# A change to a kernel

A Trainium2 kernel in raw Bass for eight cores. Each change is traced through the code before it is run; then its result is given, and at the end why.

## The inputs

From the reference program:

~~~python
kernel_name = 'mk_prb_d1_jaxref_1024_d9d627'
~~~

The reference program's inputs, by name, type and shape, before any split over the cores:

~~~text
L0_attn_x: float32 [16, 2048, 1024]
L0_attn_Wqkv: float32 [1024, 3072]
L0_attn_bqkv: float32 [3072]
L0_attn_Wproj: float32 [1024, 1024]
L0_attn_bproj: float32 [1024]
L0_attn_mapping: int32 [4096]
L0_ffn_w_gate: float32 [2816, 1024]
L0_ffn_w_up: float32 [2816, 1024]
L0_ffn_w_down: float32 [1024, 2816]
~~~

## The kernel

This version passes the check below. Parts that the changes do not touch are left out, as marked.

~~~python
import numpy as np
import ml_dtypes
import concourse.bass as bass
import concourse.mybir as mybir
from concourse.bass_utils import run_bass_kernel_spmd
from concourse.bass_core_rust import IndirectOffsetOnAxis
from contextlib import ExitStack
F32 = mybir.dt.float32
BF16 = mybir.dt.bfloat16
FP16 = mybir.dt.float16
I32 = mybir.dt.int32
U16 = mybir.dt.uint16
# ... lines 13 to 16 left out
SEQ = 2048
D = 1024
NT = SEQ // 128
NSEQ = 2
NTT = NSEQ * NT
# ... lines 22 to 24 left out
FI = 2816
NKC = D // 128
NIC = FI // 128
SCALE = 0.125
NSEG = 8
PB = [9, 9, 4]
OFFB = [0, 9, 18]
HU = 128 * PB[0]
NB = HU // 16
FD = 128 * OFFB[2]
# ... lines 35 to 50 left out
CHUNKS = []
# ... lines 52 to 57 left out
NCH = len(CHUNKS)
NWD = 3 * NKC
NPRO = 11
CHUNK_END = [min(NCH, NPRO + ((j + 1) * (NCH - NPRO) + 27) // (NTT - 4)) for j in range(NTT)]
LATE = [(k, r) for r in range(OFFB[2], NIC) for k in ("g", "u")] + [("d", r) for r in range(0, NKC, 2)]
NLATE = len(LATE)
LATE_AT = [2 + 3 * c for c in range(NLATE)]
NSHORT = 20
def unit_order():
    units, n, held = [], 0, list(range(NSHORT))
    for t in range(NTT):
        units += [(t, p, n, False) for p in range(2 if t < NSHORT else 3)]
        n += 1
        if t >= NSHORT:
# ... lines 72 to 76 left out
UNITS = unit_order()
NU = len(UNITS)
NG = UNITS[-1][2] + 1
FIRST_OF = [next(i for i, e in enumerate(UNITS) if e[0] == t) for t in range(NTT)]
LAST_OF = [max(i for i, e in enumerate(UNITS) if e[0] == t and not e[3]) for t in range(NTT)]
G_START = [next(i for i, e in enumerate(UNITS) if e[2] == n) for n in range(NG)]
G_LAST = [max(i for i, e in enumerate(UNITS) if e[2] == n) for n in range(NG)]
G_TILE = [UNITS[i][0] for i in G_LAST]
G_HELD = [UNITS[i][3] for i in G_LAST]
COL = [sum(len(UCH[e[1]]) for e in UNITS[:i]) for i in range(NU + 1)]
HELD_AT = [i for i, e in enumerate(UNITS) if e[3]]
LAG = 4
def slot_chunks(j):
    return list(range(CHUNK_END[j - 1] if j else NPRO, CHUNK_END[j]))
MORE = [("kt", 1, hp) for hp in range(HP)] + [("v", 1, kt, oc) for kt in range(4) for oc in range(2)]
# ... lines 92 to 103 left out
def fill_order():
    order = [("kt", 0, hp) for hp in range(HP)]
    order += [("q", 0, f) for f in range(4)]
    order += [("v", 0, kt, oc) for kt in range(4) for oc in range(2)]
    for j in range(NTT + 2):
        if j >= 2:
            order += [("p", j - 2, oc) for oc in range(2)]
        pair = j // 2 + 1
        if pair < NT:
# ... lines 113 to 122 left out
FILL = fill_order()
# ... lines 124 to 128 left out
    def inc(self, inst, n=1):
        inst.then_inc(self.h, n)
        self.v += n
        return self.v
def build_nc():
    nc = bass.Bass("TRN2", target_bir_lowering=False)
    xin = nc.dram_tensor("xin", [NSEQ * SEQ, D], F32, kind="ExternalInput").ap()
    Wqkv = nc.dram_tensor("Wqkv", [D, I3], F32, kind="ExternalInput").ap()
    Wproj = nc.dram_tensor("Wproj", [D, D], F32, kind="ExternalInput").ap()
    bvp = nc.dram_tensor("bvp", [2, D], F32, kind="ExternalInput").ap()
    bqk = nc.dram_tensor("bqk", [128, 2 * NKC], F32, kind="ExternalInput").ap()
    midx = nc.dram_tensor("midx", [128, 20], I32, kind="ExternalInput").ap()
    mseg = nc.dram_tensor("mseg", [1, 32], I32, kind="ExternalInput").ap()
    mrow = nc.dram_tensor("mrow", [2, D], I32, kind="ExternalInput").ap()
    wg = nc.dram_tensor("wg", [FI, D], F32, kind="ExternalInput").ap()
    wu = nc.dram_tensor("wu", [FI, D], F32, kind="ExternalInput").ap()
    wd = nc.dram_tensor("wd", [D, FI], F32, kind="ExternalInput").ap()
    ident_in = nc.dram_tensor("ident_in", [128, 128], BF16, kind="ExternalInput").ap()
    sel_in = nc.dram_tensor("sel_in", [128, 384], BF16, kind="ExternalInput").ap()
# ... lines 148 to 154 stand in the diff
    vd = [nc.dram_tensor(f"vd{s}", [(NSEG + 1) * 64, VW], BF16, kind="Internal").ap() for s in range(NSEQ)]
    BASE = 16512
    O_W0 = BASE
    O_W1 = O_W0 + 36864
    O_D = O_W1 + 36864
    O_L = O_D + 36864
    O_Q = O_L + 24576
    O_P = O_Q + 16384
    O_R = O_P + 16384
    O_END = 229344
    class Region:
        def __init__(self, start, end):
            self.at, self.end = start, end
        def place(self, name, shape, dt):
            n = 1
            for d in shape[1:]:
                n *= d
# ... lines 172 to 176 left out
    r0 = Region(O_W0, O_W1)
    wgT = [r0.place("wgT0", [128, NKC, HU], BF16)]
    wuT = [r0.place("wuT0", [128, NKC, HU], BF16)]
    r1 = Region(O_W1, O_D)
    wgT.append(r1.place("wgT1", [128, NKC, HU], BF16))
    wuT.append(r1.place("wuT1", [128, NKC, HU], BF16))
    wdT = Region(O_D, O_L).place("wdT", [128, OFFB[2], D], BF16)
# ... lines 184 to 210 left out
    po = [rl.place(f"po{i}", [128, D], F32) for i in range(2)]
# ... lines 212 to 256 left out
    lrow = rq.place("lrow", [128, D], F32)
# ... lines 258 to 268 left out
    pp = [rb.place(f"pp{i}", [128, D], F32) for i in range(2)]
# ... lines 270 to 273 left out
    with ExitStack() as st:
        psb = lambda n, s, d: st.enter_context(nc.psum_tensor(n, s, d))
        mksem = lambda n: Sem(st.enter_context(nc.semaphore(n)))
# ... lines 277 to 282 left out
        psD = [acc[0][:], acc[1][:]]
# ... lines 284 to 286 left out
        ld_ix, ld_sg, ld_c, ld_mr = mksem("ld_ix"), mksem("ld_sg"), mksem("ld_c"), mksem("ld_mr")
        ld_row, ld_wk, ld_wv, ld_wq, ld_wp = [mksem("ld_" + n) for n in ("row", "wk", "wv", "wq", "wp")]
        ix_ok, sg_int, sg_ok, sg_ps, kv_ix = [mksem(n) for n in ("ix_ok", "sg_int", "sg_ok", "sg_ps", "kv_ix")]
        zero_ok, mk_f, mk_ok, vst_ok = [mksem(n) for n in ("zero_ok", "mk_f", "mk_ok", "vst_ok")]
        xk_ld = [mksem(f"xk_ld{i}") for i in range(NKT)]
        xq_ld = [mksem(f"xq_ld{i}") for i in range(4)]
        xg_ld = [mksem(f"xg_ld{i}") for i in range(2)]
        ln_bn, ln_ag, ln_e, ln_p, ln_rs, ln_ap = [mksem("ln_" + n) for n in ("bn", "ag", "e", "p", "rs", "ap")]
        turn_pe, turn_ev = mksem("turn_pe"), mksem("turn_ev")
        fill_pe, fill_ev = mksem("fill_pe"), mksem("fill_ev")
        kt_st = [mksem(f"kt_st{i}") for i in range(2)]
        v_st = [mksem(f"v_st{i}") for i in range(4)]
        z_st = mksem("z_st")
        p_st = [mksem(f"p_st{i}") for i in range(2)]
        k_ld = [mksem(f"k_ld{i}") for i in range(2)]
        v_ld = [mksem(f"v_ld{i}") for i in range(3)]
        s_pe, s_max, s_sub, s_exp = [mksem("s_" + n) for n in ("pe", "max", "sub", "exp")]
        pv_pe, pv_eps, pv_rcp, pv_ev = [mksem("pv_" + n) for n in ("pe", "eps", "rcp", "ev")]
        w_ld = [mksem(f"w_ld{i}") for i in range(3)]
        w_am, w_sc, w_rc, w_v, w_k, w_vh, w_rnd, w_out = [
            mksem("w_" + n) for n in ("am", "sc", "rc", "v", "k", "vh", "rnd", "out")]
# ... lines 308 to 316 stand in the diff
        xqh = [mksem(f"xqh{i}") for i in range(2)]
        l_ld, l_am, l_sc, l_rc, l_v, l_k, l_vh, l_rnd, l_out, l_tr = [
            mksem("l_" + n) for n in ("ld", "am", "sc", "rc", "v", "k", "vh", "rnd", "out", "tr")]
        gate_done, up_done, down_u = mksem("gate_done"), mksem("up_done"), mksem("down_u")
        silu_ev, copy_ev, h_k, h_vh = mksem("silu_ev"), mksem("copy_ev"), mksem("h_k"), mksem("h_vh")
        x_bn, x_ag, x_e, x_p, x_rs, x_n = [mksem("x_" + n) for n in ("bn", "ag", "e", "p", "rs", "n")]
        x_am, x_sc, x_rc, x_v, x_k, x_vh, x_rnd, x_out = [
# ... lines 324 to 334 stand in the diff
                return xgk[e[1] % 4]
            return xgk[4 + e[1]] if e[1] < 4 else xg[e[1] % 2]
        def value_store(seq, kt, oc):
            return 8 * seq + 2 * kt + oc
        v_stored = lambda seq: 16 * 2 * (seq + 1)
# ... lines 340 to 346 stand in the diff
                            z_st.inc(sync.dma_start(out=kd[seq][NSEG * 128:, :], in_=kzero[:]), 16)
                            for oc in range(2):
                                z_st.inc(sync.dma_start(out=vd[seq][NSEG * 64:, 520 * oc:520 * (oc + 1)],
                                                        in_=vst[0][0:64, :, :].rearrange("p h e -> p (h e)")), 16)
                    if c < NCH:
                        kind, r, c0, cw = CHUNKS[c]
                        src = {"d": wd, "g": wg, "u": wu}[kind]
                        if c >= 3:
                            sync.wait_ge(w_k.h, c - 2)
# ... lines 356 to 363 stand in the diff
                            w_tr[b % 2].inc(sync.dma_start(
                                out=wdq_dram[128 * r:128 * (r + 1), c0:c0 + cw],
                                in_=wc[b % 2][:, 0:cw].bitcast(BF16)), 16)
                        else:
                            dst = (wgT if kind == "g" else wuT)[r // PB[0]]
                            if b == NWD:
                                sync.wait_ge(ln_ap.h, NORM[("k", NKT - 1)] + 1)
                                sync.wait_ge(kt_st[0].h, 32)
                                sync.wait_ge(kt_st[1].h, 32)
                                sync.wait_ge(z_st.h, 96)
                            if b == NWD + 2 * PB[0]:
                                sync.wait_ge(fill_pe.h, FILL[("v", 1, 3, 1)] + 1)
                                for i in range(4):
                                    sync.wait_ge(v_st[i].h, v_stored(1))
                            w_tr[b % 2].inc(sync.dma_start_transpose(
                                out=dst[:, :, 128 * (r % PB[0]):128 * (r % PB[0] + 1)],
                                in_=wc[b % 2][:].bitcast(BF16)), 16)
                    if c in (NCH - 1, NCH + 1):
# ... lines 382 to 387 stand in the diff
                        sync.wait_ge(fill_pe.h, FILL[("q", NT - 2, 3)] + 1)
# ... lines 389 to 417 stand in the diff
                        sync.wait_ge(h_out.h, u + 1)
                        if u >= 4:
                            sync.wait_ge(down_u.h, u - 3)
                        hqt[u % 4].inc(sync.dma_start_transpose(
                            out=hqT[u % 4][:, 0:PB[p], :], in_=hc[u % 2][:, 0:128 * PB[p]].bitcast(BF16)), 16)
                    for t in range(2, NTT):
                        if s == FIRST_OF[t - 1]:
                            sync.wait_ge(x_out.h, t + 1)
                            sync.wait_ge(up_done.h, COL[LAST_OF[t - 2] + 1])
                            if t - 2 < NSHORT:
# ... lines 428 to 447 stand in the diff
                                sync.wait_ge(p_st[0].h, 16 * (NTT // 2))
                                sync.wait_ge(p_st[1].h, 16 * (NTT // 2))
                            sync.wait_ge(l_out.h, c + 1)
                            if kind == "d":
                                for i in range(2):
                                    l_tr.inc(sync.dma_start_transpose(
                                        out=wdL[:, :, 128 * (r + i):128 * (r + i + 1)],
                                        in_=lc[:, 512 * i:512 * (i + 1)].bitcast(BF16)), 16)
                            else:
                                l_tr.inc(sync.dma_start_transpose(
                                    out=(wgT if kind == "g" else wuT)[2][:, :, 128 * (r - OFFB[2]):128 * (r - OFFB[2] + 1)],
                                    in_=lc[:].bitcast(BF16)), 16)
                    for t in range(NSHORT):
                        if s == FIRST_OF[t] + 1:
# ... lines 462 to 477 stand in the diff
                            sync.wait_ge(xq_st[t % 2].h, 16 * (t // 2 + 1))
                            if i < 2:
                                sync.wait_ge(l_k.h, NLATE)
                            else:
# ... lines 482 to 489 stand in the diff
                    if e[0] == "k":
                        t = e[1]
                        col = 20 * (t // 4) + 16 + t % 4
                        if t >= 4:
                            pool.wait_ge(ln_ap.h, NORM[("k", t - 4)] + 1)
                        xk_ld[t].inc(pool.indirect_dma_start(
                            xgk[t % 4][:], None, xin[:, :], IndirectOffsetOnAxis(xidx[:, col:col + 1], 0)), 16)
                    else:
                        q = e[1]
                        col = 20 * (q // NT) + q % NT
                        if q >= 6:
                            pool.wait_ge(ln_ap.h, NORM[("q", q - 2)] + 1)
                        ld = xq_ld[q] if q < 4 else xg_ld[q % 2]
                        ld.inc(pool.indirect_dma_start(
                            raw_x(e)[:], None, xin[:, :], IndirectOffsetOnAxis(xidx[:, col:col + 1], 0)), 16)
                def gather_k(j):
                    seq, jj = j // NT, j % NT
# ... lines 507 to 512 left out
                def gather_v(j):
                    seq, jj = j // NT, j % NT
                    if j >= 3:
                        pool.wait_ge(pv_pe.h, j - 2)
# ... lines 517 to 519 left out
                def norm_scale(e):
# ... lines 521 to 525 left out
                    ln_e.inc(pool.tensor_scalar(o[:, 2:3], mv[:, 13:14], 1e-5, None, ALU.add))
# ... lines 527 to 530 left out
                def x_scale(t):
# ... lines 532 to 535 left out
                    x_e.inc(pool.tensor_scalar(o[:, 2:3], mv[:, 13:14], 1e-5, None, ALU.add))
# ... lines 537 to 590 left out
                for j in range(NTT):
                    if j + 1 < NTT:
                        if j + 1 == NT:
                            for i in range(2):
                                pool.wait_ge(kt_st[i].h, 32)
                            for i in range(4):
                                pool.wait_ge(v_st[i].h, v_stored(1))
                        pool.wait_ge(s_max.h, j + 1)
                        gather_k(j + 1)
                        if j >= 1:
                            pool.wait_ge(pv_pe.h, j)
                        gather_v(j + 1)
                    if j < 2:
                        for e in normed_in(j):
                            norm_scale(e)
                    if j + 7 < NTT:
                        gather_x(("q", j + 7))
                    if j >= 2:
                        for e in normed_in(j):
                            norm_scale(e)
                    if j == NTT - 4:
# ... lines 612 to 627 stand in the diff
                    n, t = TURN[e], NORM[e]
                    pe.wait_ge(ln_ap.h, t + 1)
                    if n >= 1:
                        pe.wait_ge(turn_ev.h, n)
                    m = None
                    for c in range(NKC):
                        m = pe.transpose(psT[:, 128 * c:128 * (c + 1)], xn[t % 2][:, 128 * c:128 * (c + 1)], ident[:])
                    assert turn_pe.v == n
                    turn_pe.inc(m)
                def turn_a(j):
                    n = TURN[("a", j)]
                    pe.wait_ge(pv_ev.h, j + 1)
                    pe.wait_ge(turn_ev.h, n)
                    m = None
                    for c in range(NKC):
                        m = pe.transpose(psT[:, 128 * c:128 * (c + 1)], atk[j % 2][:, 128 * c:128 * (c + 1)], ident[:])
                    assert turn_pe.v == n
                    turn_pe.inc(m)
                def bank(n):
                    if n >= 2:
                        pe.wait_ge(fill_ev.h, n - 1)
                    assert fill_pe.v == n, (fill_pe.v, n)
                    return acc[n % 2]
                def keys(seq, hp):
# ... lines 652 to 655 left out
                    a = bank(FILL[("kt", seq, hp)])
# ... lines 657 to 660 left out
                    fill_pe.inc(m)
                def values(seq, kt, oc):
                    if seq == 0 and kt == 0 and oc == 0:
# ... lines 664 to 666 left out
                    a = bank(FILL[("v", seq, kt, oc)])
                    pe.matmul(a[:], sel[:, 256:384], rows[:, 512 * oc:512 * (oc + 1)], start=True, stop=False)
                    m = None
                    for k in range(NKC):
                        m = pe.matmul(a[:], xnTk[seq][:, k, 128 * kt:128 * (kt + 1)],
                                      Wv_sb[:, k, 512 * oc:512 * (oc + 1)], start=False, stop=(k == NKC - 1))
                    fill_pe.inc(m)
                def queries(pair, f):
# ... lines 675 to 678 left out
                    a = bank(FILL[("q", pair, f)])
# ... lines 680 to 685 left out
                    fill_pe.inc(m)
                def scores(j):
                    b, pair = j % 2, j // 2
                    pe.wait_ge(k_ld[b].h, 32 * (j // 2 + 1))
                    pe.wait_ge(fill_ev.h, FILL[("q", pair, 3)] + 1)
# ... lines 691 to 696 left out
                    mask = rows[:, 64 * (j % NT):64 * (j % NT) + 64].rearrange("p q -> p () q").broadcast_to((128, HP, 64))
# ... lines 698 to 709 left out
                def weigh(j):
# ... lines 711 to 724 left out
                    pv_pe.inc(m)
                def project(j, oc):
                    if j == 0 and oc == 0:
                        pe.wait_ge(ld_wp.h, 16 * NKC)
                    if oc == 0:
                        pe.wait_ge(turn_ev.h, TURN[("a", j)] + 1)
                    a = bank(FILL[("p", j, oc)])
                    pe.matmul(a[:], sel[:, 128:256], rows[:, 512 * oc:512 * (oc + 1)], start=True, stop=False)
                    m = None
                    for c in range(NKC):
                        m = pe.matmul(a[:], atT[j % 2][:, c, :], Wp_sb[:, c, 512 * oc:512 * (oc + 1)],
                                      start=False, stop=(c == NKC - 1))
                    fill_pe.inc(m)
# ... lines 738 to 760 left out
                for j in range(NTT + 1):
# ... lines 762 to 771 left out
                    if pair < NT:
# ... lines 773 to 781 left out
                for s in range(NU + LAG):
                    if s < NU:
# ... lines 784 to 792 left out
                        if s == 0:
                            pe.wait_ge(w_tr[0].h, moved(NWD + 2 * PB[0] - 2))
                            pe.wait_ge(w_tr[1].h, moved(NWD + 2 * PB[0] - 1))
                        if s == 1:
                            pe.wait_ge(w_tr[0].h, moved(NCH - 2))
                            pe.wait_ge(w_tr[1].h, moved(NCH - 1))
                        if s == LAST_OF[NSHORT]:
# ... lines 800 to 809 left out
                            for k in range(NKC):
                                m = pe.matmul(psG[g % 3][:, 0:iw], xq[:, k, :], wgT[p][:, k, i0:i0 + iw],
                                              start=(k == 0), stop=(k == NKC - 1))
                            gate_done.inc(m)
                            if g >= 3:
                                pe.wait_ge(copy_ev.h, g - 2)
                            elif g == 0:
                                pe.wait_ge(pv_ev.h, NTT)
                            for k in range(NKC):
                                m = pe.matmul(psV[g % 3][:, 0:iw], xq[:, k, :], wuT[p][:, k, i0:i0 + iw],
                                              start=(k == 0), stop=(k == NKC - 1))
                            up_done.inc(m)
                            if g == 0:
                                project(NTT - 1, 0)
                                project(NTT - 1, 1)
                    u = s - LAG
                    if u >= 0:
# ... lines 827 to 833 stand in the diff
                        m = None
                        for oc in range(2):
                            for k in range(PB[p]):
                                wrows = wdL[:, k, 512 * oc:512 * (oc + 1)] if p == 2 else \
                                    wdT[:, OFFB[p] + k, 512 * oc:512 * (oc + 1)]
                                m = pe.matmul(psD[oc], hqT[u % 4][:, k, :], wrows,
                                              start=(u == G_START[n] and k == 0),
                                              stop=(u == G_LAST[n] and k == PB[p] - 1))
                        down_u.inc(m)
            @blk.scalar
            def _(act):
                def quant(c):
                    cw = CHUNKS[c][3]
                    act.wait_ge(w_v.h, c + 1)
                    w_k.inc(act.activation(wki[:, 0:cw], wrow[c % 3][:, 0:cw], AF.Copy, scale=QS14, bias=-0.5))
                    act.wait_ge(w_k.h, c + 1)
                    if c >= 2:
                        act.wait_ge(w_tr[c % 2].h, moved(c - 2))
# ... lines 852 to 860 left out
                def untwist_x(e):
                    n, t = TURN[e], e[1]
                    if e[0] == "k":
                        dst = xnTk[t // 4][:, :, 128 * (t % 4):128 * (t % 4 + 1)]
                    else:
                        dst = xnT[(t // 2) % 2][:, :, 128 * (t % 2):128 * (t % 2 + 1)]
                        if t >= 4:
                            act.wait_ge(fill_pe.h, FILL[("q", t // 2 - 2, 3)] + 1)
                    act.wait_ge(turn_pe.h, n + 1)
                    assert turn_ev.v == n
                    turn_ev.inc(act.copy(dst, psT[:].rearrange("p (c t) -> p c t", t=128)))
                def untwist_a(j):
                    n = TURN[("a", j)]
                    act.wait_ge(turn_pe.h, n + 1)
                    if j >= 2:
                        act.wait_ge(fill_pe.h, FILL[("p", j - 2, 1)] + 1)
                    assert turn_ev.v == n
                    turn_ev.inc(act.copy(atT[j % 2][:], psT[:].rearrange("p (c t) -> p c t", t=128)))
                def key_out(seq, hp):
                    n = FILL[("kt", seq, hp)]
                    act.wait_ge(fill_pe.h, n + 1)
# ... lines 882 to 892 left out
                def value_out(seq, kt, oc):
                    n, i = FILL[("v", seq, kt, oc)], value_store(seq, kt, oc)
                    act.wait_ge(fill_pe.h, n + 1)
# ... lines 896 to 898 left out
                    fill_ev.inc(act.copy(vst[i % 4][:, :, 0:64], h64(acc[n % 2][:])))
                    act.wait_ge(fill_ev.h, n + 1)
                    v_st[i % 4].inc(act.dma_start(
                        out=vd[seq][128 * kt:128 * (kt + 1), 520 * oc:520 * (oc + 1)],
                        in_=vst[i % 4][:].rearrange("p h e -> p (h e)")), 16)
                def query_out(pair, f):
                    n = FILL[("q", pair, f)]
                    act.wait_ge(fill_pe.h, n + 1)
                    if f == 0 and pair >= 2:
                        act.wait_ge(s_pe.h, 2 * (pair - 1))
                    assert fill_ev.v == n
                    act.activation(QT[pair % 2][:, 2 * f, :], acc[n % 2][:, 0:256], AF.Identity,
                                   bias=bq_sb[:, 2 * f:2 * f + 1], scale=1.0)
                    fill_ev.inc(act.activation(QT[pair % 2][:, 2 * f + 1, :], acc[n % 2][:, 256:512], AF.Identity,
                                               bias=bq_sb[:, 2 * f + 1:2 * f + 2], scale=1.0))
                def exponent(j):
                    act.wait_ge(s_sub.h, j + 1)
                    if j >= 2:
                        act.wait_ge(pv_pe.h, j - 1)
                    s_exp.inc(act.activation(sexp[j % 2][:], ssub[:], AF.Exp, scale=SCALE))
                def project_out(j):
                    for oc in range(2):
                        n = FILL[("p", j, oc)]
                        act.wait_ge(fill_pe.h, n + 1)
                        if j >= 2 and oc == 0:
                            act.wait_ge(p_st[j % 2].h, 16 * (j // 2))
# ... lines 925 to 931 stand in the diff
                                           bias=xr[t % 2][:, 1:2], scale=xr[t % 2][:, 0:1]))
                def x_cells(t):
                    act.wait_ge(x_v.h, t + 1)
                    x_k.inc(act.activation(xki[:], xb[t % 2][:], AF.Copy, scale=QS14, bias=-0.5))
                def x_centres(t):
                    act.wait_ge(x_k.h, t + 1)
                    if t >= 2:
                        act.wait_ge(xqt[t % 2].h, 16 * (t // 2))
                    x_vh.inc(act.activation(xc[t % 2][:].bitcast(FP16), xki[:], AF.Copy, scale=C_MUL, bias=C_ADD))
                ld_ix.inc(act.dma_start(out=mix[:], in_=midx[:, :]), 16)
                ld_sg.inc(act.dma_start(out=sgi[:], in_=mseg[:, :]), 16)
                ld_c.inc(act.dma_start(out=ident[:], in_=ident_in[:, :]), 16)
                ld_c.inc(act.dma_start(out=sel[:], in_=sel_in[:, :]), 16)
                ld_c.inc(act.dma_start(out=onesr[:], in_=ones_in[:, :]), 16)
                ld_c.inc(act.dma_start(out=iota[:], in_=iota_in[:, :]), 16)
                ld_mr.inc(act.dma_start(out=mri[:], in_=mrow[:, :]), 16)
                ld_c.inc(act.dma_start(out=bq_sb[:], in_=bqk[:, :]), 16)
# ... lines 949 to 998 left out
                for j in range(NTT + 1):
# ... lines 1000 to 1013 left out
                        quant(now[0])
                    pair = j // 2 + 1
                    if pair < NT:
                        query_out(pair, 2 * (j % 2))
                        query_out(pair, 2 * (j % 2) + 1)
                    for e in more_fills(j):
                        if e[0] == "kt":
                            key_out(e[1], e[2])
                        else:
                            value_out(e[1], e[2], e[3])
                    if j >= 1:
                        untwist_a(j - 1)
                    if j == NTT - 4:
                        x_norm(0)
                    if j == NTT - 2:
                        x_cells(0)
                        x_centres(0)
                        x_norm(1)
# ... lines 1032 to 1038 stand in the diff
                    hw = 128 * PB[UNITS[u][1]] if hq_now else 0
                    if hq_now:
                        act.wait_ge(h_v.h, u + 1)
                        h_k.inc(act.activation(hki[:, 0:hw], sg[u % 2][:, 0:hw], AF.Copy, scale=QS14, bias=-0.5))
                    for t in xt:
                        x_cells(t)
                    if hq_now:
                        act.wait_ge(h_k.h, u + 1)
                        if u >= 2:
                            act.wait_ge(hqt[(u - 2) % 4].h, 16 * ((u - 2) // 4 + 1))
                        elif u == 0:
                            act.wait_ge(w_tr[0].h, moved(NCH - 2))
                            act.wait_ge(w_tr[1].h, moved(NCH - 1))
                        h_vh.inc(act.activation(hc[u % 2][:, 0:hw].bitcast(FP16), hki[:, 0:hw], AF.Copy,
                                                scale=C_MUL, bias=C_ADD))
                    for t in xt:
                        x_centres(t)
                    for c in range(NLATE):
                        if s == LATE_AT[c] + 2:
                            act.wait_ge(l_v.h, c + 1)
                            l_k.inc(act.activation(lki[:], lrow[:], AF.Copy, scale=QS14, bias=-0.5))
                            act.wait_ge(l_k.h, c + 1)
# ... lines 1061 to 1066 stand in the diff
                            act.wait_ge(gate_done.h, g + 1)
                            silu_ev.inc(act.activation(sg[s % 2][:, i0:i0 + iw], psG[g % 3][:, 0:iw], AF.Silu))
                            act.wait_ge(up_done.h, g + 1)
                            if c == 0 and s >= 2:
                                act.wait_ge(h_mul.h, s - 1)
                            copy_ev.inc(act.copy(su[s % 2][:, i0:i0 + iw], psV[g % 3][:, 0:iw]))
                            if g == 0:
                                project_out(NTT - 1)
                    for t in range(2, NTT):
                        if s == FIRST_OF[t - 2]:
                            x_norm(t)
            @blk.vector
            def _(dve):
                def w_absmax(c):
                    cw = CHUNKS[c][3]
                    dve.wait_ge(w_ld[c % 3].h, 16 * (c // 3 + 1))
                    w_am.inc(dve.tensor_reduce(wam[:, 0:cw // 16], blocks(wrow[c % 3][:, 0:cw]), AX.X, ALU.max,
                                               apply_absolute_value=True))
# ... lines 1085 to 1098 left out
                def w_round(c):
                    b = wc[c % 2][:, 0:CHUNKS[c][3]]
                    dve.wait_ge(w_vh.h, c + 1)
                    w_rnd.inc(dve.tensor_scalar(b, b, GRID, GRID, ALU.add, ALU.subtract))
# ... lines 1103 to 1146 left out
                def weight_sum(j):
                    dve.wait_ge(pv_pe.h, j + 1)
# ... lines 1149 to 1181 left out
                def x_round(t):
                    b = xc[t % 2][:]
                    dve.wait_ge(x_vh.h, t + 1)
                    x_rnd.inc(dve.tensor_scalar(b, b, GRID, GRID, ALU.add, ALU.subtract))
# ... lines 1186 to 1190 left out
                def l_pre(c):
                    dve.wait_ge(l_ld.h, 16 * (c + 1))
                    l_am.inc(dve.tensor_reduce(lam[:], blocks(lrow[:]), AX.X, ALU.max, apply_absolute_value=True))
# ... lines 1194 to 1197 left out
                def l_divide(c):
                    dve.wait_ge(l_rc.h, c + 1)
                    l_v.inc(dve.tensor_tensor(blocks(lrow[:]), blocks(lrow[:]), spread(lrc[:], 64), ALU.mult))
                def l_post(c):
                    dve.wait_ge(l_vh.h, c + 1)
                    l_rnd.inc(dve.tensor_scalar(lc[:], lc[:], GRID, GRID, ALU.add, ALU.subtract))
# ... lines 1204 to 1207 left out
                ix_ok.inc(dve.tensor_scalar(xidx[:, 0:20], mix[:], 2047.0, 0.0, ALU.min, ALU.add))
                ix_ok.inc(dve.tensor_scalar(xidx[:, 20:40], mix[:], 2047.0, 2048.0, ALU.min, ALU.add))
# ... lines 1210 to 1222 left out
                mk_f.inc(dve.tensor_scalar(mrf[:], mri[:], -2047.0, 0.0, ALU.add, ALU.max))
# ... lines 1224 to 1229 left out
                kv_ix.inc(dve.tensor_scalar(kgi[:], psS[:, 0:32], 128.0, iota[:, 0:1], ALU.mult, ALU.add))
                sgp = psS[:, 0:32].rearrange("p (j h) -> p j h", h=2)
                kv_ix.inc(dve.tensor_scalar(vgi[0:64, :], sgp[0:64, :, 0], 64.0, iota[0:64, 1:2], ALU.mult, ALU.add))
                kv_ix.inc(dve.tensor_scalar(vgi[64:128, :], sgp[64:128, :, 1], 64.0, iota[64:128, 1:2],
                                            ALU.mult, ALU.add))
# ... lines 1235 to 1242 left out
                for j in range(NTT + 1):
# ... lines 1244 to 1276 left out
                    if j < NTT and now and now[-1] == NCH - 1:
                        left = True
                    elif left:
                        w_round(NCH - 1)
                        w_rescale(NCH - 1)
                        left = False
                    if j == NTT - 4:
                        x_stats(0)
                        x_aggr(0)
                    if j == NTT - 3:
                        x_pre(0)
                    if j == NTT - 2:
                        x_stats(1)
                        x_aggr(1)
                    if j == NTT - 1:
                        x_round(0)
                        x_rescale(0)
                        x_pre(1)
# ... lines 1295 to 1311 stand in the diff
                    u = s - 1
                    b = s - 2
                    pre = 0 <= u < NU
                    post = 0 <= b < NU
                    xt = [t for t in range(2, NTT) if s == FIRST_OF[t - 2]]
                    xr_ = [t for t in range(2, NTT) if s == FIRST_OF[t - 1]]
                    if pre:
                        nb = 8 * PB[UNITS[u][1]]
                        h = sg[u % 2][:, 0:16 * nb]
                        dve.wait_ge(silu_ev.h, COL[u + 1])
                        dve.wait_ge(copy_ev.h, COL[u + 1])
                        h_mul.inc(dve.tensor_mul(h, h, su[u % 2][:, 0:16 * nb]))
                    if post:
                        nw = 8 * PB[UNITS[b][1]]
                        w = hc[b % 2][:, 0:16 * nw]
                        dve.wait_ge(h_vh.h, b + 1)
                        h_rnd.inc(dve.tensor_scalar(w, w, GRID, GRID, ALU.add, ALU.subtract))
# ... lines 1329 to 1353 left out
                    for c in range(NLATE):
                        if s == LATE_AT[c]:
                            l_pre(c)
                        if s == LATE_AT[c] + 1:
                            l_divide(c)
                        if s == LATE_AT[c] + 2:
# ... lines 1360 to 1368 left out
def kernel(L0_attn_x, L0_attn_Wqkv, L0_attn_bqkv, L0_attn_Wproj, L0_attn_bproj,
           L0_attn_mapping, L0_ffn_w_gate, L0_ffn_w_up, L0_ffn_w_down):
    x = np.ascontiguousarray(np.asarray(L0_attn_x, dtype=np.float32).reshape(16 * SEQ, D))
    bqkv = np.asarray(L0_attn_bqkv, np.float32)
    bproj = np.asarray(L0_attn_bproj, np.float32)
    mapping = np.asarray(L0_attn_mapping, np.int32)[0:SEQ]
    p = np.arange(128)
    consts = dict(
# ... lines 1377 to 1383 left out
        wg=np.ascontiguousarray(np.asarray(L0_ffn_w_gate, np.float32)),
        wu=np.ascontiguousarray(np.asarray(L0_ffn_w_up, np.float32)),
        wd=np.ascontiguousarray(np.asarray(L0_ffn_w_down, np.float32)),
# ... lines 1387 to 1393 left out
    for c in range(8):
        m = dict(consts)
        m["xin"] = np.ascontiguousarray(x[c * NSEQ * SEQ:(c + 1) * NSEQ * SEQ, :])
# ... lines 1397 to 1399 left out
    return np.concatenate(outs, axis=0).reshape(16, SEQ, D)
~~~

## The check

Each version is built for the chip and then run in the instruction-level simulator with its race detector on. The run must end, and the outputs must be finite and agree with the reference within bounds. A version can fail by a data race, a semaphore race, a deadlock, NaN or inf, wrong values, a read of memory that it has not written, or a refusal by the build. The simulator fills memory that was never written with NaN and refuses most reads of bytes that still belong to an earlier tile. The race detector takes semaphore waits and drains, with what follows from them, as order. Queue order serves between TensorE's matmuls and transposes, except in the row-tile case below; on another engine it does not order a compute instruction's write after an earlier compute instruction's read, whatever the distance. It also counts as data races, when nothing orders them, two engines on one PSUM bank and 32-partition quadrant, reads included; two matmuls from different row tiles of one tiling mode into one bank and quadrant; and two Pool instructions in which different Q7 cores both read or both write the same 16 partitions, the cores being counted from each operand's start partition. A wait on an engine's compute instruction covers its earlier compute instructions. Most reads of SBUF or PSUM bytes last written under another tensor's name are refused, padding included.

## Change 1, to the kernel above

~~~diff
--- before.py
+++ after.py
@@ -148,7 +148,6 @@
     ones_in = nc.dram_tensor("ones_in", [1, 128], BF16, kind="ExternalInput").ap()
     iota_in = nc.dram_tensor("iota_in", [128, 2], F32, kind="ExternalInput").ap()
     out = nc.dram_tensor("out", [NSEQ * SEQ, D], F32, kind="ExternalOutput").ap()
-    partial_dram = nc.dram_tensor("partial_dram", [NSEQ * SEQ, D], F32, kind="Internal").ap()
     wdq_dram = nc.dram_tensor("wdq_dram", [D, FD], BF16, kind="Internal").ap()
     xq_dram = nc.dram_tensor("xq_dram", [NSHORT * 128, D], BF16, kind="Internal").ap()
     kd = [nc.dram_tensor(f"kd{s}", [(NSEG + 1) * 128, 512], BF16, kind="Internal").ap() for s in range(NSEQ)]
@@ -308,9 +307,8 @@
         w_tr = [mksem(f"w_tr{i}") for i in range(2)]
         wd_tr = mksem("wd_tr")
         xld = [mksem(f"xld{i}") for i in range(2)]
-        pld = [mksem(f"pld{i}") for i in range(2)]
-        padd = [mksem(f"padd{i}") for i in range(2)]
-        ost = [mksem(f"ost{i}") for i in range(2)]
+        x_add = [mksem(f"x_add{i}") for i in range(2)]
+        o_add = [mksem(f"o_add{i}") for i in range(2)]
         xqt = [mksem(f"xqt{i}") for i in range(2)]
         hqt = [mksem(f"hqt{i}") for i in range(4)]
         xq_st = [mksem(f"xq_st{i}") for i in range(2)]
@@ -324,11 +322,10 @@
             mksem("x_" + n) for n in ("am", "sc", "rc", "v", "k", "vh", "rnd", "out")]
         h_mul, h_am, h_sc, h_rc, h_v, h_rnd, h_out = [
             mksem("h_" + n) for n in ("mul", "am", "sc", "rc", "v", "rnd", "out")]
-        resid = mksem("resid")
+        down_ev = mksem("down_ev")
         late_trs = [0]
         for _k, _r in LATE:
             late_trs.append(late_trs[-1] + (2 if _k == "d" else 1))
-        add_count = [sum(1 for m in range(n + 1) if m % 2 == n % 2 and not G_HELD[m]) for n in range(NG)]
         moved = lambda c: 16 * (c // 2 + 1)
         def raw_x(e):
             if e[0] == "k":
@@ -340,7 +337,7 @@
         with nc.Block() as blk:
             @blk.sync
             def _(sync):
-                for c in range(NCH + 2):
+                for c in range(NCH + 3):
                     if c == 3:
                         sync.wait_ge(vst_ok.h, 1)
                         for seq in range(NSEQ):
@@ -356,8 +353,8 @@
                         w_ld[c % 3].inc(sync.dma_start(
                             out=wrow[c % 3][:, 0:cw],
                             in_=src[128 * r:128 * (r + 1), c0:c0 + cw]), 16)
-                    if c >= 2:
-                        b = c - 2
+                    if c >= 3:
+                        b = c - 3
                         kind, r, c0, cw = CHUNKS[b]
                         sync.wait_ge(w_out.h, b + 1)
                         if kind == "d":
@@ -382,6 +379,25 @@
                         t = (c - (NCH - 1)) // 2
                         sync.wait_ge(ln_ap.h, len(NORM))
                         xld[t].inc(sync.dma_start(out=xb[t][:], in_=xin[128 * t:128 * (t + 1), :]), 16)
+                def turn_wd(r0, r1):
+                    for r in range(r0, r1):
+                        wd_tr.inc(sync.dma_start_transpose(
+                            out=wdT[:, :, 128 * r:128 * (r + 1)],
+                            in_=wdq_dram[128 * r:128 * (r + 1), :]), 16)
+                def late_load(c):
+                    kind, r = LATE[c]
+                    if c == 0:
+                        sync.wait_ge(fill_pe.h, FILL[("q", NT - 1, 3)] + 1)
+                    else:
+                        sync.wait_ge(l_k.h, c)
+                    if kind == "d":
+                        l_ld.inc(sync.dma_start(
+                            out=lrow[:].rearrange("p (a c) -> p a c", a=2),
+                            in_=wd[128 * r:128 * (r + 2), FD:FI].rearrange("(a p) c -> p a c", p=128)), 16)
+                    else:
+                        l_ld.inc(sync.dma_start(
+                            out=lrow[:], in_=(wg if kind == "g" else wu)[128 * r:128 * (r + 1), :]), 16)
+                late_load(0)
                 for t in range(2):
                     sync.wait_ge(x_out.h, t + 1)
                     if t == 0:
@@ -389,29 +405,19 @@
                     xqt[t].inc(sync.dma_start_transpose(out=xqT[t][:], in_=xc[t][:].bitcast(BF16)), 16)
                     sync.wait_ge(x_k.h, t + 1)
                     xld[t].inc(sync.dma_start(out=xb[t][:], in_=xin[128 * (t + 2):128 * (t + 3), :]), 16)
-                sync.wait_ge(w_tr[0].h, moved(NWD - 2))
-                sync.wait_ge(w_tr[1].h, moved(NWD - 1))
-                sync.wait_ge(pv_pe.h, NTT)
-                for r in range(NKC):
-                    wd_tr.inc(sync.dma_start_transpose(
-                        out=wdT[:, :, 128 * r:128 * (r + 1)],
-                        in_=wdq_dram[128 * r:128 * (r + 1), :]), 16)
+                    if t == 0:
+                        sync.wait_ge(w_tr[0].h, moved(NWD - 2))
+                        sync.wait_ge(w_tr[1].h, moved(NWD - 1))
+                        sync.wait_ge(pv_pe.h, NTT)
+                        turn_wd(0, 2)
+                turn_wd(2, 5)
                 sync.wait_ge(w_tr[0].h, moved(NCH - 2))
                 sync.wait_ge(w_tr[1].h, moved(NCH - 1))
-                for r in range(2):
-                    sync.wait_ge(p_st[r].h, 16)
-                    pld[r].inc(sync.dma_start(out=pp[r][:], in_=partial_dram[128 * r:128 * (r + 1), :]), 16)
-                for s in range(0, NU + 7):
+                for s in range(0, NU + 2):
                     for t in range(4, NTT):
                         if s == FIRST_OF[t - 3] + 1:
                             sync.wait_ge(x_k.h, t - 1)
                             xld[t % 2].inc(sync.dma_start(out=xb[t % 2][:], in_=xin[128 * t:128 * (t + 1), :]), 16)
-                    for n in range(NG):
-                        if s == G_LAST[n] + LAG + 1:
-                            t = G_TILE[n]
-                            dst = partial_dram if t < NSHORT and not G_HELD[n] else out
-                            sync.wait_ge(resid.h, 2 * (n + 1))
-                            ost[n % 2].inc(sync.dma_start(out=dst[128 * t:128 * (t + 1), :], in_=pp[n % 2][:]), 16)
                     u = s - 2
                     if 0 <= u < NU:
                         p = UNITS[u][1]
@@ -428,20 +434,12 @@
                                 sync.wait_ge(xq_st[t % 2].h, 16 * (t // 2))
                             xqt[t % 2].inc(sync.dma_start_transpose(out=xqT[t % 2][:],
                                                                     in_=xc[t % 2][:].bitcast(BF16)), 16)
+                    if s == 2:
+                        turn_wd(5, NKC)
                     for c in range(NLATE):
                         kind, r = LATE[c]
-                        if s == LATE_AT[c] - 1:
-                            if c == 0:
-                                sync.wait_ge(fill_pe.h, FILL[("q", NT - 1, 3)] + 1)
-                            else:
-                                sync.wait_ge(l_k.h, c)
-                            if kind == "d":
-                                l_ld.inc(sync.dma_start(
-                                    out=lrow[:].rearrange("p (a c) -> p a c", a=2),
-                                    in_=wd[128 * r:128 * (r + 2), FD:FI].rearrange("(a p) c -> p a c", p=128)), 16)
-                            else:
-                                l_ld.inc(sync.dma_start(
-                                    out=lrow[:], in_=(wg if kind == "g" else wu)[128 * r:128 * (r + 1), :]), 16)
+                        if c >= 1 and s == LATE_AT[c] - 1:
+                            late_load(c)
                         if s == LATE_AT[c] + 3:
                             if c == 0:
                                 sync.wait_ge(fill_ev.h, len(FILL))
@@ -462,16 +460,6 @@
                             sync.wait_ge(xqt[t % 2].h, 16 * (t // 2 + 1))
                             xq_st[t % 2].inc(sync.dma_start(out=xq_dram[128 * t:128 * (t + 1), :],
                                                             in_=xqT[t % 2][:].rearrange("p k c -> p (k c)")), 16)
-                    for n in range(2, NG):
-                        if s == G_LAST[n - 2] + LAG + 2:
-                            t = G_TILE[n]
-                            sync.wait_ge(ost[n % 2].h, 16 * (n // 2))
-                            if G_HELD[n]:
-                                sync.wait_ge(ost[t % 2].h, 16 * (t // 2 + 1))
-                            else:
-                                sync.wait_ge(p_st[t % 2].h, 16 * (t // 2 + 1))
-                            pld[n % 2].inc(sync.dma_start(out=pp[n % 2][:],
-                                                          in_=partial_dram[128 * t:128 * (t + 1), :]), 16)
                     for i, u in enumerate(HELD_AT):
                         if s == u - 2:
                             t = UNITS[u][0]
@@ -482,8 +470,8 @@
                                 sync.wait_ge(up_done.h, COL[HELD_AT[i - 2] + 1])
                             xqh[i % 2].inc(sync.dma_start(out=xqH[i % 2][:].rearrange("p k c -> p (k c)"),
                                                           in_=xq_dram[128 * t:128 * (t + 1), :]), 16)
-                sync.wait_ge(ost[0].h, 16 * ((NG + 1) // 2))
-                sync.wait_ge(ost[1].h, 16 * (NG // 2))
+                sync.wait_ge(o_add[0].h, 16 * ((NG + 1) // 2))
+                sync.wait_ge(o_add[1].h, 16 * (NG // 2))
             @blk.gpsimd
             def _(pool):
                 def gather_x(e):
@@ -612,16 +600,25 @@
                         x_scale(0)
                     if j == NTT - 2:
                         x_scale(1)
-                for s in range(0, NU + 2):
+                for s in range(0, NU + LAG + 3):
+                    for n in range(NG):
+                        if s == G_LAST[n] + LAG + 2:
+                            t = G_TILE[n]
+                            pool.wait_ge(down_ev.h, 2 * (n + 1))
+                            pool.wait_ge(x_add[t % 2].h, 16 * (t // 2 + 1))
+                            if G_HELD[n]:
+                                pool.wait_ge(o_add[t % 2].h, 16 * (t // 2 + 1))
+                            o_add[n % 2].inc(pool.dma_start(out=out[128 * t:128 * (t + 1), :], in_=pp[n % 2][:],
+                                                            accum_op=ALU.add), 16)
                     for t in range(2, NTT):
                         if s == FIRST_OF[t - 2]:
                             x_scale(t)
-                    for n in range(NG):
-                        if s == G_LAST[n] + 1 and not G_HELD[n]:
-                            t = G_TILE[n]
-                            pool.wait_ge(pld[n % 2].h, 16 * (n // 2 + 1))
-                            padd[n % 2].inc(pool.dma_start(out=pp[n % 2][:], in_=xin[128 * t:128 * (t + 1), :],
-                                                           accum_op=ALU.add), 16)
+                    for t in range(NTT):
+                        if s == FIRST_OF[t] + 2:
+                            pool.wait_ge(p_st[t % 2].h, 16 * (t // 2 + 1))
+                            x_add[t % 2].inc(pool.dma_start(out=out[128 * t:128 * (t + 1), :],
+                                                            in_=xin[128 * t:128 * (t + 1), :],
+                                                            accum_op=ALU.add, max_dma_last_dim=4096), 16)
             @blk.tensor
             def _(pe):
                 def turn_x(e):
@@ -827,7 +824,7 @@
                         t, p, n, held = UNITS[u]
                         pe.wait_ge(hqt[u % 4].h, 16 * (u // 4 + 1))
                         if u == G_START[n] and n >= 1:
-                            pe.wait_ge(resid.h, 2 * n)
+                            pe.wait_ge(down_ev.h, 2 * n)
                         if u == 0:
                             pe.wait_ge(wd_tr.h, 16 * NKC)
                             pe.wait_ge(fill_ev.h, len(FILL))
@@ -925,7 +922,7 @@
                         assert fill_ev.v == n
                         fill_ev.inc(act.copy(po[j % 2][:, 512 * oc:512 * (oc + 1)], acc[n % 2][:]))
                     act.wait_ge(fill_ev.h, FILL[("p", j, 1)] + 1)
-                    p_st[j % 2].inc(act.dma_start(out=partial_dram[128 * j:128 * (j + 1), :], in_=po[j % 2][:]), 16)
+                    p_st[j % 2].inc(act.dma_start(out=out[128 * j:128 * (j + 1), :], in_=po[j % 2][:]), 16)
                 def x_norm(t):
                     act.wait_ge(x_rs.h, t + 1)
                     x_n.inc(act.activation(xb[t % 2][:], xb[t % 2][:], AF.Identity,
@@ -1032,7 +1029,7 @@
                     if j == NTT:
                         x_cells(1)
                         x_centres(1)
-                for s in range(0, NU + 2):
+                for s in range(0, NU + LAG + 2):
                     u = s - 2
                     xt = [t for t in range(2, NTT) if s == FIRST_OF[t - 1]]
                     hq_now = 0 <= u < NU
@@ -1061,6 +1058,13 @@
                             if c >= 1:
                                 act.wait_ge(l_tr.h, 16 * late_trs[c])
                             l_vh.inc(act.activation(lc[:].bitcast(FP16), lki[:], AF.Copy, scale=C_MUL, bias=C_ADD))
+                    for n in range(NG):
+                        if s == G_LAST[n] + LAG + 1:
+                            act.wait_ge(down_u.h, G_LAST[n] + 1)
+                            if n >= 2:
+                                act.wait_ge(o_add[n % 2].h, 16 * (n // 2))
+                            for oc in range(2):
+                                down_ev.inc(act.copy(pp[n % 2][:, 512 * oc:512 * (oc + 1)], psD[oc]))
                     if s < NU:
                         for c, (i0, iw) in enumerate(UCH[UNITS[s][1]]):
                             g = COL[s] + c
@@ -1295,17 +1299,7 @@
                     if j == NTT:
                         x_round(1)
                         x_rescale(1)
-                for s in range(0, NU + LAG + 1):
-                    for n in range(NG):
-                        if s == G_LAST[n] + LAG + 1:
-                            dve.wait_ge(down_u.h, G_LAST[n] + 1)
-                            if G_HELD[n]:
-                                dve.wait_ge(pld[n % 2].h, 16 * (n // 2 + 1))
-                            else:
-                                dve.wait_ge(padd[n % 2].h, 16 * add_count[n])
-                            for oc in range(2):
-                                resid.inc(dve.tensor_add(pp[n % 2][:, 512 * oc:512 * (oc + 1)], psD[oc],
-                                                         pp[n % 2][:, 512 * oc:512 * (oc + 1)]))
+                for s in range(0, NU + 2):
                     for t in range(2, NTT):
                         if s == FIRST_OF[t - 2] + 1:
                             x_pre(t)
~~~

### Trace

1. Hunks in order.
   - `partial_dram` goes.
   - `pld`, `padd`, `ost` and `resid` give way to `x_add[2]`, `o_add[2]` and `down_ev`; `add_count` goes.
   - The sync chunk loop runs to NCH+3, with `b = c - 3`.
   - `turn_wd` and `late_load` become helpers. `late_load(0)` moves ahead of the x loop, and the wdT transposes split 0-2, 2-5, 5-8.
   - The `pp` loads and `out` stores leave the sync queue. The final waits are on `o_add`.
   - Pool issues two accumulating DMAs into `out`: `pp` (o_add) and `xin` (x_add).
   - PE waits on `down_ev` for psD reuse.
   - ACT stores `po` into `out` and copies psD into `pp`.
   - DVE loses the residual adds.

2. Chunk pipeline. NWD is 24 and the g/u rows below 18 give 36, so NCH=60. Could the later transpose starve `quant`? `quant(c)` waits `w_tr[c % 2]` for chunk c-2, which sync now issues at step c+1. That step first waits `w_k >= c-1`, which is the first instruction of quant(c-2), and then `w_out >= c-1`. Both precede quant(c). At c=3, b=0; at c=62, b=59. No cycle is found.

3. Among the waits between those steps, at c=59 sync waits `ln_ap >= len(NORM)`. The transpose of chunk 57 now comes after it, at c=60, and quant(59) needs that transpose. CHUNK_END[26]=11+1350//28=59 and CHUNK_END[27]=60, so chunk 59 is the slot chunk of j=27 and quant(59) falls in j=28. Pool gathers q=31 at j=24 and there waits `ln_ap` of q=29. That puts the norm of 29 at j=24 or before, and by the same spacing the norm of 31 at about j=26, ahead of quant(59). The exact lines of `normed_in` are left out; the printed waits show no cycle.

4. `late_load(0)`. It waits `fill_pe` past `("q", NT-1, 3)`. `lrow` sits in the region at O_Q, whose 16384 bytes equal a bf16 [128, 8, 1024] weight. The wait is the same as before, only earlier on the queue. PE reaches that fill at j=29. x_stats(0) at j=28 and x_stats(1) at j=30 use loads issued at c=59 and c=61, so nothing earlier hangs on it.

5. wdT. The first two transposes now follow `x_out >= 1`, `x_k >= 1` and `pv_pe >= NTT`, where `x_out >= 2` used to come first. Which attention buffers lie under O_D is left out. `pv_pe >= NTT` still guards what the weighing reads, and the earlier cover of untwist_a(31) through x_out(1) is gone. No conflict can be shown from printed lines. PE at u=0 (s=4) waits `wd_tr >= 128`. The last three transposes are issued at s=2, after `h_out >= 1`, which needs the gate and up of units 0 and 1 but no down matmul. That order ends.

6. psD and `pp`. ACT at s=G_LAST[n]+5 waits `down_u`, then copies two halves, reaching `down_ev = 2(n+1)`. For n=0 that is s=6. PE starts group 1's down at s=6 (u=2) and waits `down_ev >= 2`, after its own gate matmuls of s=6. ACT does this copy before its s=6 silu, so no circle forms. Reuse of `pp[0]` by n=2 at s=10 waits `o_add[0] >= 16`, issued by Pool at s=7. An fp32 PSUM read by ScalarE into SBUF is legal. `pp` is fully written under its own name before the DMA reads it.

7. Contents of `out`. `project_out` stores all 128 rows of tile j, `p_st` counts the store, and x_add waits `p_st[t % 2] >= 16*(t//2+1)`. Successive p_st stores of a parity are serialized by `act.wait_ge(p_st[j % 2].h, 16 * (j // 2))`, so this wait is unambiguous. A held group also waits `o_add[t % 2]`. o_add n follows down_ev, which follows ACT's wait on o_add n-2, so o_add is serialized too. Accumulating from the Pool queue is the legal engine for it. How `max_dma_last_dim` counts is something the Trainium skill does not say.

8. x_add: are its increments serialized? The issue line is `if s == FIRST_OF[t] + 2`, and the use is `pool.wait_ge(x_add[t % 2].h, 16 * (t // 2 + 1))` at `s == G_LAST[n] + LAG + 2`. The first tiles have two units each, so FIRST_OF is 0, 2, 4, 6 and G_LAST is 1, 3, 5, 7. Issues: t=0 at s=2, t=1 at s=4, t=2 at s=6, t=3 at s=8. Waits: tile 0 at s=7, tile 1 at s=9, tile 2 at s=11.

9. At s=7 Pool waits `x_add[0] >= 16` while both t=0 and t=2 have been issued on `x_add[0]`. Does anything make t=2 start after t=0 ends? The waits between the two issues are `p_st[1] >= 16`, `p_st[0] >= 32` and those of x_scale; `x_add` is waited on nowhere else in the printed lines. o_add(0), the only consumer, comes one step later than the second issue. So nothing orders the two completions.

10. The Trainium skill's DMA page says that two DMAs in flight sharing one semaphore let a wait on the first pass early, because engine completions of the second fill the count, and that DMAs of one queue do not complete in order. Value 16 can thus be made up of increments of t=0 and t=2. The same holds for `x_add[1]` at s=9, with t=1 and t=3 (issued at s=8). A middle tile, t=10: issued at s=22, waited on at s=21+6=27, while t=12 is issued at s=26. So every early pair overlaps by one trip.

11. Consequence beyond the semaphore: o_add(0) read-modify-writes rows 0-127 of `out` and could meet x_add(0) still in flight there. The memory hazard follows from the ambiguous wait, which is met first. The removed `padd` chain had no such overlap: padd n+2 needed pld n+2, then ost n, then resid n.

12. Weighing. The chunk lag, psD handover, `pp` reuse and late loads close by printed waits, and the O_D overlay stays open on unseen lines. The x_add sharing does not depend on unseen lines: two same-parity DMAs are outstanding when the intermediate count is awaited, on every schedule. The forecast is a semaphore race at Pool's wait on `x_add[0] >= 16`, with the resulting data race on `out` behind it. The doubt left is whether the detector takes one Pool DMA queue as ordered.

Verdict before the run: it fails with a semaphore race (chance of passing: 20 in 100).

### Result

The version failed with a semaphore race.

~~~text
SemaphoreRace: Pool (I-1850) waits for semaphore $180 x_add0 >= 16, which can be met by Pool (I-1830) (incremented it to 16) and also by Pool (I-1848) (incremented it to 32): on hardware the wait may pass after either.
~~~

## Trying a fix

Steps 8 to 10 found this fault. In the message, I-1830 is the `x_add0` DMA of tile 0, I-1848 that of tile 2, and I-1850 the wait before tile 0's `o_add`. Pool must await each parity's previous `x_add` before issuing the next.

~~~diff
--- before.py
+++ after.py
@@ -617,4 +617,6 @@
                         if s == FIRST_OF[t] + 2:
                             pool.wait_ge(p_st[t % 2].h, 16 * (t // 2 + 1))
+                            if t >= 2:
+                                pool.wait_ge(x_add[t % 2].h, 16 * (t // 2))
                             x_add[t % 2].inc(pool.dma_start(out=out[128 * t:128 * (t + 1), :],
                                                             in_=xin[128 * t:128 * (t + 1), :],
~~~

Tile 2 is now issued only after tile 0's 16 counts have arrived, and so on per parity. Every later wait, the held groups' included, then has one meaning. The new wait needs only a DMA already issued, so it adds no circle. `o_add` is already serialized through ACT and `down_ev`. The remaining risk is the earlier `wdT` writes over attention buffers whose placement is left out. Chance of passing: 84 in 100.

The patched version passed the check.

The run confirms the cause: with the one added wait the race is gone, and no second fault shows, on the simulator alone, since the patched version was not run on a chip. The `wdT` risk in the forecast did not show. The patch cures the fault and gives up the overlap of two `xin` adds of one parity. Four `x_add` semaphores, taken by `t % 4`, should be another mend that keeps it: tile 4 is issued at s=10, after the wait for tile 0 at s=7. That version was not run.

## Why change 1 failed

The deciding rule is in the message and on the Trainium skill's DMA page: two DMAs in flight on one semaphore can let the first one's wait pass early. Before the change the chain through `pld`, `ost` and `resid` held each `padd`. A chip could be harmed too: the `pp` accumulate could start beside tile 0's unfinished add, and that page says a write landing in between can be lost.

The trace in hindsight. The forecast was right, and steps 8 and 9 decided it; step 10's numbers recount correctly. Step 9 calls `o_add(0)` the only consumer, but tile 0's held group also waits on `x_add[0]`, much later; this changes nothing in the verdict.

Step 2 left out the c=59 wait, which step 3 supplies. The patched version keeps the same chunk loop and its run ends, which bears out that there is no cycle. The result settles step 12's doubt: Pool's DMA queue is not taken as order between the increments of these two DMAs. Step 12 says too much with "outstanding when the intermediate count is awaited, on every schedule": both adds are issued by then, but tile 0's may already have landed, and the fault is that nothing makes it so. Step 11's overlap on `out` was not reported apart from the semaphore race, and the patched version closes it with the early wait. Step 3's timing rested on left-out `normed_in`, and step 5 on the left-out layout under `O_D`, where the patched version shows no conflict. Step 5 also left out three waits that sync makes at s=2 before the last three `wdT` transposes, `x_out >= 3`, `up_done` through unit 1 and `xq_st[0] >= 16`. None of them needs the down matmuls that wait for those transposes, and the patched run ends.

To carry over. When DMAs on a two-way semaphore lose the waits that chained them, list the issue and wait trips of each parity: if a second DMA can be issued before the first one's own count is awaited, either something must order it after the first one's completion, or it needs another semaphore, or the wait must take the total of both, as the one on `wd_tr` takes all eight.
